# A change to a kernel

A Trainium2 kernel in Tile. Each change is traced through the code before it is run; then its result is given, and at the end why.

## The inputs

From the reference program:

~~~python
kernel_name = 'mk_conv_preact_d2_conv_nchw256_27b024'
~~~

The reference program's inputs, by name, type and shape:

~~~text
x: float32 [8, 256, 64, 64]
L0_conv_w1: float32 [32, 256]
L0_conv_b1: float32 [32]
L0_conv_w2: float32 [32, 256]
L0_conv_b2: float32 [32]
L0_conv_w3: float32 [256, 256]
L0_conv_b3: float32 [256]
L0_conv_bn1_g: float32 [320]
L0_conv_bn1_b: float32 [320]
L0_conv_bn1_m: float32 [320]
L0_conv_bn1_v: float32 [320]
L0_conv_cw1: float32 [32, 320]
L0_conv_bn2_g: float32 [32]
L0_conv_bn2_b: float32 [32]
L0_conv_bn2_m: float32 [32]
L0_conv_bn2_v: float32 [32]
L0_conv_cw2: float32 [288, 32]
L0_conv_cb2: float32 [288]
L1_conv_Wq: float32 [256, 256]
L1_conv_bq: float32 [256]
L1_conv_Wk: float32 [256, 256]
L1_conv_bk: float32 [256]
L1_conv_Wv: float32 [256, 256]
L1_conv_bv: float32 [256]
L1_conv_Wp: float32 [64, 2]
L1_conv_bp: float32 [64]
L1_conv_Wfc: float32 [2304, 256]
L1_conv_w1: float32 [256, 1, 3, 3]
L1_conv_w2: float32 [256, 1, 3, 3]
L1_conv_rate1: float32 []
L1_conv_rate2: float32 []
~~~

## The kernel

This version passes the check below.

~~~python
from contextlib import ExitStack
import numpy as np
import concourse.bass as bass
import concourse.tile as tile
from concourse import mybir
from concourse.masks import make_identity
from concourse._compat import with_exitstack
F32 = mybir.dt.float32
BF16 = mybir.dt.bfloat16
AF = mybir.ActivationFunctionType
ALU = mybir.AluOpType
AX = mybir.AxisListType
PSUM = bass.MemoryType.PSUM
DRAM = bass.MemoryType.DRAM
P = 128
C = 256
NCT = C // P
H = W = 64
HW = H * W
R = 8
BAND = R * W
NB = H // R
GN_EPS = 1e-5
BN_EPS = 1e-5
REL = 32
KK = 9
NG = P // REL
NTAP = KK * NCT
KT = (NTAP + NG - 1) // NG
HP = W + 2
HR = R + 2
HEADS = 4
HD = C // HEADS
KA = 7
PAD = KA // 2
WP = W + 2 * PAD
TQ = 8
NT = W // TQ
NQ = TQ * TQ
RP = R + 2 * PAD
KW = TQ + 2 * PAD
NKEY = KW * KW
CHUNK = R * KW
NPROB = 2 * CHUNK
KPIECE = R // 2
NEG = -1.0e30
AHEAD = NB + 3
AHEAD0 = 2 * NB + 4
STEPS = NCT * NT // 2
CB3, CBQ, CBK, CBP, CWP0, CWP1, CW1, CW2, CBV, CB2 = 0, 1, 2, 3, 4, 5, 6, 15, 24, 25
NCHAN = 34
PG, PB, PM, PV, PB21, PG2, PB2, PM2, PV2 = 0, 3, 6, 9, 12, 13, 14, 15, 16
NPAR = 17
RLOC, RR1, RR2 = 0, WP, WP + 1
NROW = WP + 2
def taps(first, last, i, j):
    r0, r1 = max(first, 1 - i), min(last, H + 1 - i)
    return r0, r1, max(0, 1 - j), min(W, W + 1 - j)
@with_exitstack
def conv_layers_kernel(ctx: ExitStack, tc: tile.TileContext, ins: dict, out: bass.AP):
    nc = tc.nc
    x_in = ins["x"]
    B = x_in.shape[0]
    const = ctx.enter_context(tc.tile_pool(name="const", bufs=1))
    def x_tile(name):
        return w0.tile([P, NCT, BAND], F32, tag="x", name=name, bufs=6)
    def load_x(b, i, use):
        t = x_tile(f"x_{use}_{b}_{i}")
        nc.sync.dma_start(
            out=t, in_=x_in[b].rearrange("(t p) n -> p t n", p=P)[:, :, i * BAND : (i + 1) * BAND]
        )
        return t
    def load(name, shape, src=None):
        t = const.tile(shape, F32, name=f"c_{name}")
        nc.scalar.dma_start(out=t, in_=ins[name] if src is None else src)
        return t
    gmat = load("gmat", [P, P])
    par = load("par", [P, NPAR])
    chan = load("chan", [P, NCT, NCHAN], ins["chan"].rearrange("(t p) n -> p t n", p=P))
    rowp = load("rowp", [P, NROW], ins["rowp"].partition_broadcast(P))
    w12 = load("w12", [P, NCT, P], ins["w12"].rearrange("(t p) n -> p t n", p=P))
    w3 = load("w3", [P, NCT, C], ins["w3"].rearrange("(t p) n -> p t n", p=P))
    c1 = load("c1", [P, 3, P])
    c2 = load("c2", [P, KT, P])
    wq = load("wq", [P, NCT, C], ins["wq"].rearrange("(t p) n -> p t n", p=P))
    wk = load("wk", [P, NCT, C], ins["wk"].rearrange("(t p) n -> p t n", p=P))
    wv = load("wv", [P, NCT, C], ins["wv"].rearrange("(t p) n -> p t n", p=P))
    wfc = const.tile([P, NCT, KK - 1, C], F32, name="c_wfc")
    wfc_in = ins["wfc"].rearrange("(t p) k n -> p t k n", p=P)
    nc.scalar.dma_start(out=wfc, in_=wfc_in[:, :, : KK - 1])
    ident = const.tile([P, P], F32, name="ident")
    make_identity(nc, ident)
    identb = const.tile([P, NQ], BF16, name="identb")
    maskb = const.tile([P, NKEY], BF16, name="maskb")
    with tc.tile_pool(name="setup", bufs=1) as setup:
        mask32 = setup.tile([P, NQ + NKEY], F32, name="mask32")
        nc.scalar.dma_start(out=mask32, in_=ins["mask"])
        nc.vector.tensor_copy(identb, mask32[:, :NQ])
        nc.vector.tensor_copy(maskb, mask32[:, NQ:])
    probs = [const.tile([P, 2, NPROB], F32, name=f"prob_{i}") for i in range(3)]
    for t in probs:
        nc.gpsimd.memset(t, 0.0)
    def rstd_(out_, var, eps):
        nc.vector.tensor_scalar(out_, var, eps, None, ALU.add)
        nc.scalar.activation(out_, out_, AF.Sqrt)
        nc.vector.reciprocal(out_, out_)
    bn1s = const.tile([P, 3], F32, name="bn1s")
    bn1b = const.tile([P, 3], F32, name="bn1b")
    bn2s = const.tile([P, 1], F32, name="bn2s")
    bn2b = const.tile([P, 1], F32, name="bn2b")
    for s, t, g, b_, m, v, n, p in (
        (bn1s, bn1b, PG, PB, PM, PV, 3, P),
        (bn2s, bn2b, PG2, PB2, PM2, PV2, 1, P),
    ):
        rstd_(s, par[:p, v : v + n], BN_EPS)
        nc.vector.tensor_mul(s, s, par[:p, g : g + n])
        nc.vector.tensor_mul(t, s, par[:p, m : m + n])
        nc.vector.tensor_sub(t, par[:p, b_ : b_ + n], t)
    with tc.tile_pool(name="last", bufs=1) as setup:
        last = setup.tile([P, NCT, 1, C], F32, name="last")
        nc.scalar.dma_start(out=last, in_=wfc_in[:, :, KK - 1 :])
        for kt in range(NCT):
            nc.vector.tensor_sub(wfc[:, kt], wfc[:, kt], last[:, kt].to_broadcast([P, KK - 1, C]))
    bq = const.tile([P, NCT], F32, name="bq")
    for ct in range(NCT):
        nc.vector.tensor_scalar(bq[:, ct : ct + 1], chan[:, ct, CBQ : CBQ + 1], HD**-0.5, None, ALU.mult)
    rate1, rate2 = rowp[:, RR1 : RR1 + 1], rowp[:, RR2 : RR2 + 1]
    nc.vector.tensor_scalar(wv, wv, rate1, None, ALU.mult)
    bv = const.tile([P, NCT], F32, name="bv")
    for ct in range(NCT):
        nc.vector.tensor_mul(bv[:, ct : ct + 1], chan[:, ct, CBV : CBV + 1], rate1)
    loc = rowp[:, RLOC : RLOC + WP]
    pecol = const.tile([P, WP], F32, name="pecol")
    perow = const.tile([P, WP], F32, name="perow")
    nc.vector.tensor_scalar(
        pecol, loc, chan[:, 0, CWP0 : CWP0 + 1], chan[:, 0, CBP : CBP + 1], ALU.mult, ALU.add
    )
    nc.vector.tensor_scalar(perow, loc, chan[:, 0, CWP1 : CWP1 + 1], None, ALU.mult)
    stat = ctx.enter_context(tc.tile_pool(name="stat", bufs=2))
    w0 = ctx.enter_context(tc.tile_pool(name="l0", bufs=2))
    w1 = ctx.enter_context(tc.tile_pool(name="l1", bufs=2))
    ps = ctx.enter_context(tc.tile_pool(name="ps", bufs=1, space=PSUM))
    dram = ctx.enter_context(tc.tile_pool(name="dram", bufs=3 * NB, space=DRAM))
    def bn_stats(st, xt, ct, i):
        nc.vector.bn_stats(st[:, ct, i, :], xt[:, ct, :])
    class Image:
        def __init__(self):
            self.x2, self.x3, self.h2, self.xc, self.x1 = {}, {}, {}, {}, {}
            self.yp, self.vc, self.vt, self.xr, self.pe = {}, {}, {}, {}, {}
            self.qb, self.kb, self.hid, self.sums = {}, {}, {}, {}
    images = [Image() for b in range(B)]
    place, later = [0], []
    def after(n, f):
        later.append((place[0] + n, f))
    def advance():
        place[0] += 1
        ready = [f for p, f in later if p <= place[0]]
        later[:] = [d for d in later if d[0] > place[0]]
        for f in ready:
            f()
    def gn_affine(st, name, done):
        mv = stat.tile([P, NCT, 2], F32, name=f"mv_{name}", tag="mv")
        for ct in range(NCT):
            nc.vector.bn_aggr(mv[:, ct, :], st[:, ct, :, :])
        mean, var = mv[:, :, 0], mv[:, :, 1]
        gm = stat.tile([P, NCT], F32, name=f"gm_{name}", tag="gm")
        d = stat.tile([P, NCT], F32, name=f"d_{name}", tag="d")
        sc = stat.tile([P, NCT], F32, name=f"sc_{name}", tag="sc")
        bi = stat.tile([P, NCT], F32, name=f"bi_{name}", tag="bi")
        def group_means(v, k):
            pg = ps.tile([P, NCT], F32, name=f"pg_{name}_{k}", tag="gen", bufs=5)
            nc.tensor.matmul(pg, gmat, v, start=True, stop=True)
            return pg
        def a1():
            pg = group_means(mean, 0)
            after(1, lambda: a2(pg))
        def a2(pg):
            nc.vector.tensor_copy(gm, pg)
            nc.vector.tensor_sub(d, mean, gm)
            nc.vector.tensor_mul(d, d, d)
            nc.vector.tensor_add(d, d, var)
            after(2, a3)
        def a3():
            pg = group_means(d, 1)
            after(1, lambda: a4(pg))
        def a4(pg):
            nc.vector.tensor_scalar(sc, pg, GN_EPS, None, ALU.add)
            after(1, a5)
        def a5():
            nc.scalar.activation(sc, sc, AF.Sqrt)
            after(2, a6)
        def a6():
            nc.vector.reciprocal(sc, sc)
            nc.vector.scalar_tensor_tensor(bi, gm, -1.0, sc, ALU.mult, ALU.mult)
            done(sc, bi)
        after(2, a1)
    def first_stats(b, i):
        im = images[b]
        if i == 0:
            im.st0 = stat.tile([P, NCT, NB, 6], F32, tag="st", name=f"st0_{b}")
        x = load_x(b, i, "s")
        def take():
            for ct in range(NCT):
                bn_stats(im.st0, x, ct, i)
        after(8, take)
    def scaled_weights(b):
        im = images[b]
        def scale(sc, bi):
            im.w12s = w0.tile([P, NCT, P], F32, tag="w12s", name=f"w12s_{b}", bufs=1)
            im.w3s = w0.tile([P, NCT, C], F32, tag="w3s", name=f"w3s_{b}", bufs=1)
            for kt in range(NCT):
                nc.vector.tensor_scalar(im.w12s[:, kt], w12[:, kt], sc[:, kt : kt + 1], None, ALU.mult)
                nc.vector.tensor_scalar(im.w3s[:, kt], w3[:, kt], sc[:, kt : kt + 1], None, ALU.mult)
            after(2, lambda: through(bi))
        def through(bi):
            pb = ps.tile([P, 1 + NCT], F32, tag="gen", name=f"pb_{b}", bufs=5)
            for m, w in enumerate((w12, w3[:, :, :P], w3[:, :, P:])):
                for kt in range(NCT):
                    nc.tensor.matmul(
                        pb[:, m : m + 1], w[:, kt], bi[:, kt : kt + 1], start=(kt == 0), stop=(kt == NCT - 1)
                    )
            after(1, lambda: biases(pb))
        def biases(pb):
            im.bias = w0.tile([P, 1 + NCT], F32, tag="bias", name=f"bias_{b}")
            nc.vector.tensor_add(im.bias[:, 0:1], pb[:, 0:1], par[:, PB21 : PB21 + 1])
            for ct in range(NCT):
                nc.vector.tensor_add(
                    im.bias[:, 1 + ct : 2 + ct], pb[:, 1 + ct : 2 + ct], chan[:, ct, CB3 : CB3 + 1]
                )
        gn_affine(im.st0, f"a{b}", scale)
    def small_maps(b, i):
        im = images[b]
        p12 = ps.tile([P, R, W], F32, tag="gen", name=f"p12_{b}_{i}", bufs=5)
        for kt in range(NCT):
            nc.tensor.matmul(p12, im.w12s[:, kt, :], im.xc[i][:, kt, :], start=(kt == 0), stop=(kt == NCT - 1))
        t = im.x2[i] = w0.tile([P, HR, W], F32, tag="x2", name=f"x2_{b}_{i}", bufs=3)
        bias = im.bias
        for q, (dst, src) in enumerate(((1, 0), (0, 0), (0, 1))):
            n = W - (q != 1)
            s = slice(32 * q, 32 * q + 32)
            nc.scalar.activation(
                t[s, 1 : 1 + R, dst : dst + n], p12[s, :, src : src + n], AF.Identity, bias=bias[s, 0:1]
            )
        nc.scalar.activation(t[96:128, 0:R, :], p12[96:128], AF.Identity, bias=bias[96:128, 0:1])
        nc.scalar.activation(t[0:32, 1 : 1 + R, 0:1], p12[0:32, :, 1:2], AF.Identity, bias=bias[0:32, 0:1])
        nc.scalar.activation(
            t[64:96, 1 : 1 + R, W - 1 : W], p12[64:96, :, W - 2 : W - 1], AF.Identity, bias=bias[64:96, 0:1]
        )
        if i == 0:
            nc.gpsimd.tensor_copy(t[0:96, 0, :], t[0:96, 2, :])
        else:
            nc.gpsimd.tensor_copy(t[0:96, 0, :], im.x2[i - 1][0:96, R, :])
            nc.gpsimd.tensor_copy(im.x2[i - 1][0:96, R + 1, :], t[0:96, 1, :])
        if i == NB - 1:
            nc.gpsimd.tensor_copy(t[0:96, R + 1, :], t[0:96, R - 1, :])
    def value_maps(b, i, mt):
        im = images[b]
        if mt == 0:
            t = im.x3[i] = w0.tile([P, NCT, HR, HP], F32, tag="x3", name=f"x3_{b}_{i}", bufs=3)
            nc.gpsimd.memset(t[:, :, :, 0:1], 0.0)
            nc.gpsimd.memset(t[:, :, :, HP - 1 : HP], 0.0)
            if i == 0:
                nc.gpsimd.memset(t[:, :, 0, 1 : 1 + W], 0.0)
            if i == NB - 1:
                nc.gpsimd.memset(t[:, :, HR - 1, 1 : 1 + W], 0.0)
        t = im.x3[i]
        p3 = ps.tile([P, R, W], F32, tag="gen", name=f"p3_{b}_{i}_{mt}", bufs=5)
        for kt in range(NCT):
            nc.tensor.matmul(
                p3, im.w3s[:, kt, mt * P : (mt + 1) * P], im.xc[i][:, kt, :],
                start=(kt == 0), stop=(kt == NCT - 1),
            )
        nc.scalar.activation(t[:, mt, 1 : 1 + R, 1 : 1 + W], p3, AF.Identity, bias=im.bias[:, 1 + mt : 2 + mt])
        if mt == NCT - 1 and i:
            nc.gpsimd.tensor_copy(t[:, :, 0, 1 : 1 + W], im.x3[i - 1][:, :, R, 1 : 1 + W])
            nc.gpsimd.tensor_copy(im.x3[i - 1][:, :, HR - 1, 1 : 1 + W], t[:, :, 1, 1 : 1 + W])
    def hidden_maps(b, i):
        im = images[b]
        hids = []
        def hidden(t):
            n = P if t == 0 else 96
            hid = w0.tile([P, R, W], F32, tag="hid", name=f"hid_{b}_{i}_{t}")
            nc.scalar.activation(
                hid[:n], im.x2[i][:n, t : t + R, :], AF.Relu, bias=bn1b[:n, t : t + 1], scale=bn1s[:n, t : t + 1]
            )
            hids.append(hid)
        def conv(t):
            n = P if t == 0 else 96
            if t == 0:
                im.ph = ps.tile([P, BAND], F32, tag="gen", name=f"ph_{b}_{i}", bufs=5)
            nc.tensor.matmul(im.ph, c1[:n, t, :], hids[t][:n], start=(t == 0), stop=(t == 2))
        def relu():
            im.h2[i] = w0.tile([P, BAND], F32, tag="h2", name=f"h2_{b}_{i}")
            nc.scalar.activation(im.h2[i], im.ph, AF.Relu, bias=bn2b, scale=bn2s)
        hidden(0)
        hidden(1)
        after(2, lambda: conv(0))
        after(3, lambda: conv(1))
        after(3, lambda: hidden(2))
        after(5, lambda: conv(2))
        after(6, relu)
    def tap_weights(b, i, s, alone):
        im = images[b]
        todo = []
        for g in range(min(NG, NTAP - NG * s)):
            k, ct = divmod(NG * s + g, NCT)
            q = slice(g * REL, (g + 1) * REL)
            pw = ps.tile([P, R, W], F32, tag="gen", name=f"pw_{b}_{i}_{ct}_{k}", bufs=5)
            nc.tensor.matmul(pw, c2[q, s, :], im.h2[i][q, :], start=True, stop=True)
            todo.append((k, ct, pw))
        def products(todo):
            for k, ct, pw in todo:
                vector = alone and ct
                if k:
                    prod = w0.tile([P, R, W], F32, tag="prod", name=f"prod_{b}_{i}_{ct}_{k}", bufs=4)
                elif vector:
                    prod = im.sums[ct] = ps.tile([P, R, W], F32, tag="acc", name=f"sum_{b}_{i}_{ct}")
                else:
                    prod = im.sums[ct] = w0.tile([P, R, W], F32, tag="sum", name=f"sum_{b}_{i}_{ct}", bufs=2)
                nc.vector.scalar_tensor_tensor(
                    prod, pw, chan[:, ct, CB2 + k : CB2 + k + 1],
                    im.x3[i][:, ct, k // 3 : k // 3 + R, k % 3 : k % 3 + W], ALU.add, ALU.mult,
                )
                total = im.sums[ct]
                engine = nc.vector if vector else nc.gpsimd
                if k:
                    engine.tensor_add(total, total, prod)
                if k == KK - 1:
                    xb = im.xc[i][:, ct, :]
                    engine.tensor_add(xb, total.rearrange("p r c -> p (r c)"), xb)
                    after(7, lambda ct=ct: take(ct))
        def take(ct):
            if i == 0 and ct == 0:
                im.st1 = stat.tile([P, NCT, NB, 6], F32, tag="st1", name=f"st1_{b}")
            bn_stats(im.st1, im.xc[i], ct, i)
            if ct == NCT - 1:
                t = im.x1[i] = dram.tile([P, NCT, BAND], F32, tag="x1", name=f"x1_{b}_{i}")
                nc.sync.dma_start(out=t, in_=im.xc[i])
        after(1, lambda: products(todo[:2]))
        if todo[2:]:
            after(2, lambda: products(todo[2:]))
    def norm_rows(b):
        im = images[b]
        def keep(sc, bi):
            im.sc, im.bi = sc, bi
        gn_affine(im.st1, f"b{b}", keep)
    def load_rows(b, i):
        im = images[b]
        yp = im.yp[i] = w1.tile([P, NCT, RP, WP], F32, tag="yp", name=f"yp_{b}_{i}", bufs=3)
        x1 = {j: im.x1[j].rearrange("p t (r c) -> p t r c", r=R) for j in range(max(i - 1, 0), min(i + 2, NB))}
        for ct in range(NCT):
            nc.sync.dma_start(out=yp[:, ct, PAD : PAD + R, PAD : PAD + W], in_=x1[i][:, ct])
            if i:
                nc.sync.dma_start(out=yp[:, ct, :PAD, PAD : PAD + W], in_=x1[i - 1][:, ct, R - PAD :])
            if i < NB - 1:
                nc.sync.dma_start(out=yp[:, ct, PAD + R :, PAD : PAD + W], in_=x1[i + 1][:, ct, :PAD])
    def normalise(b, i, ct):
        im = images[b]
        yp = im.yp[i]
        a = PAD if i == 0 else 0
        z = PAD + R if i == NB - 1 else RP
        v = yp[:, ct, a:z, PAD : PAD + W]
        nc.scalar.activation(v, v, AF.Identity, bias=im.bi[:, ct : ct + 1], scale=im.sc[:, ct : ct + 1])
        if ct < NCT - 1:
            return
        e = PAD + W - 1
        for d in range(1, PAD + 1):
            nc.gpsimd.tensor_copy(yp[:, :, a:z, PAD - d : PAD - d + 1], yp[:, :, a:z, PAD + d : PAD + d + 1])
            nc.gpsimd.tensor_copy(yp[:, :, a:z, e + d : e + d + 1], yp[:, :, a:z, e - d : e - d + 1])
        for d in range(1, PAD + 1):
            if i == 0:
                nc.gpsimd.tensor_copy(yp[:, :, PAD - d, :], yp[:, :, PAD + d, :])
            if i == NB - 1:
                nc.gpsimd.tensor_copy(yp[:, :, z - 1 + d, :], yp[:, :, z - 1 - d, :])
    def values(b, j, ct):
        im = images[b]
        yp, first = (im.yp[j], 0) if j < NB else (im.yp[j - 1], R)
        nr = min(R, WP - j * R)
        vc = im.vc[j, ct] = w1.tile([P, NT, CHUNK], F32, tag="vc", name=f"vc_{b}_{j}_{ct}")
        for a in range(0, nr, KPIECE):
            m = min(KPIECE, nr - a)
            pv = ps.tile([P, KPIECE, WP], F32, tag="gen", name=f"pv_{b}_{j}_{ct}_{a}", bufs=5)
            for kt in range(NCT):
                nc.tensor.matmul(
                    pv[:, :m], wv[:, kt, ct * P : (ct + 1) * P], yp[:, kt, first + a : first + a + m, :],
                    start=(kt == 0), stop=(kt == NCT - 1),
                )
            v = pv[:, :m, :KW]
            nc.scalar.copy(
                vc[:, :, a * KW : (a + m) * KW].rearrange("p t (r c) -> p t r c", c=KW),
                bass.AP(v.tensor, v.offset, [v.ap[0], (TQ, NT), v.ap[1], v.ap[2]]),
            )
    def value_tile(b, j, u):
        im = images[b]
        n = min(R, WP - j * R) * KW
        pvt = ps.tile([CHUNK, 2, C], F32, tag="gen", name=f"pvt_{b}_{j}_{u}", bufs=5)
        for g in range(2):
            for ct in range(NCT):
                nc.tensor.transpose(pvt[:n, g, ct * P : (ct + 1) * P], im.vc[j, ct][:, 2 * u + g, :n], ident)
        vt = im.vt[j, u] = w1.tile([CHUNK, 2, C], F32, tag="vt", name=f"vt_{b}_{j}_{u}", bufs=9)
        nc.scalar.copy(vt[:n], pvt[:n])
    def position(b, i):
        a = 0 if i == 0 else i * R + 2 * PAD
        n = (i + 1) * R + 2 * PAD - a
        pe = images[b].pe[i] = w1.tile([P, KW, WP], F32, tag="pe", name=f"pe_{b}_{i}", bufs=1)
        nc.gpsimd.tensor_add(
            pe[:, :n],
            pecol.unsqueeze(1).to_broadcast([P, n, WP]),
            perow[:, a : a + n].unsqueeze(2).to_broadcast([P, n, WP]),
        )
    def queries(b, i, ct):
        im = images[b]
        nm = f"{b}_{i}_{ct}"
        kb = im.kb[i, ct] = w1.tile([P, KW, WP], F32, tag="kb", name=f"kb_{nm}", bufs=3)
        if i:
            nc.gpsimd.tensor_copy(kb[:, : 2 * PAD], im.kb[i - 1, ct][:, R:])
        qb = im.qb[i, ct] = w1.tile([P, NT, TQ, TQ], F32, tag="qb", name=f"qb_{nm}")
        pq = ps.tile([P, R, W], F32, tag="gen", name=f"pq_{nm}", bufs=5)
        for kt in range(NCT):
            nc.tensor.matmul(
                pq, wq[:, kt, ct * P : (ct + 1) * P], im.yp[i][:, kt, PAD : PAD + R, PAD : PAD + W],
                start=(kt == 0), stop=(kt == NCT - 1),
            )
        nc.scalar.activation(
            qb.rearrange("p t r c -> p r t c"), pq.rearrange("p r (t c) -> p r t c", c=TQ),
            AF.Identity, bias=bq[:, ct : ct + 1], scale=HD**-0.5,
        )
    def keys(b, i, ct):
        im = images[b]
        first = 2 * PAD if i else 0
        kb, pe = im.kb[i, ct], im.pe[i]
        for a in range(first, KW, KPIECE):
            n = min(KPIECE, KW - a)
            pk = ps.tile([P, KPIECE, WP], F32, tag="gen", name=f"pk_{b}_{i}_{ct}_{a}", bufs=5)
            for kt in range(NCT):
                nc.tensor.matmul(
                    pk[:, :n], wk[:, kt, ct * P : (ct + 1) * P], im.yp[i][:, kt, a : a + n, :],
                    start=(kt == 0), stop=(kt == NCT - 1),
                )
            nc.vector.scalar_tensor_tensor(
                kb[:, a : a + n].rearrange("p r c -> p (r c)"), pk[:, :n].rearrange("p r c -> p (r c)"),
                chan[:, ct, CBK : CBK + 1], pe[:, a - first : a - first + n].rearrange("p r c -> p (r c)"),
                ALU.add, ALU.add,
            )
    half = [slice(0, HD), slice(HD, P)]
    turn = [0]
    def score_tile(nm):
        return ps.tile([P, 2, 512], F32, tag="sco", name=f"sco_{nm}")
    def scores(b, i, ct, m):
        im = images[b]
        qb, kb = im.qb[i, ct], im.kb[i, ct]
        nm = f"{b}_{i}_{ct}_{m}"
        sco = score_tile(nm)
        for t in range(2):
            for h in range(2):
                nc.tensor.matmul(sco[half[t], h, :NKEY], identb[half[h]], maskb[half[h]], start=True, stop=False)
        for t in range(2):
            for h in range(2):
                c0 = (2 * m + t) * TQ
                nc.tensor.matmul(
                    sco[half[t], h, :NKEY], qb[half[h], 2 * m + t].rearrange("p r c -> p (r c)"),
                    kb[half[h], :, c0 : c0 + KW], start=False, stop=True,
                )
        nmax = w1.tile([P, 2], F32, tag="nmax", name=f"nmax_{nm}", bufs=4)
        nc.vector.tensor_reduce(nmax, sco[:, :, :NKEY], AX.X, ALU.max, negate=True)
        return sco, nmax
    def exponentials(nm, sco, nmax):
        prob = probs[turn[0] % len(probs)]
        turn[0] += 1
        tot = w1.tile([P, 2], F32, tag="tot", name=f"tot_{nm}", bufs=4)
        for h in range(2):
            nc.scalar.activation(
                prob[:, h, :NKEY], sco[:, h, :NKEY], AF.Exp, bias=nmax[:, h : h + 1], accum_out=tot[:, h : h + 1]
            )
        return prob, tot
    def probabilities(prob, tot):
        nc.vector.reciprocal(tot, tot)
        for h in range(2):
            nc.scalar.activation(prob[:, h, :NKEY], prob[:, h, :NKEY], AF.Copy, scale=tot[:, h : h + 1])
    def transposed(nm, prob):
        ptp = ps.tile([CHUNK, 2, 2, P], F32, tag="gen", name=f"ptp_{nm}", bufs=5)
        for h in range(2):
            for ch in range(2):
                nc.tensor.transpose(ptp[:, h, ch], prob[:, h, ch * CHUNK : (ch + 1) * CHUNK], ident)
        pt = w1.tile([CHUNK, 2, 2, P], F32, tag="pt", name=f"pt_{nm}")
        nc.scalar.copy(pt, ptp)
        return pt
    def weighted_values(b, i, ct, m, pt, sco):
        im = images[b]
        po = sco[:, 0, 256 : 256 + 2 * NQ].rearrange("p (r c) -> p r c", r=R)
        for t in range(2):
            for ch in range(2):
                n = min(R, WP - (i + ch) * R) * KW
                for h in range(2):
                    nc.tensor.matmul(
                        po[half[h], :, t * TQ : (t + 1) * TQ],
                        im.vt[i + ch, m][:n, t, (2 * ct + h) * HD : (2 * ct + h + 1) * HD],
                        pt[:n, h, ch, t * NQ : (t + 1) * NQ],
                        start=(ch == 0), stop=(ch == 1),
                    )
        return po
    def add_values(b, i, ct, m, po):
        x = images[b].xr[i][:, ct].rearrange("p (r c) -> p r c", r=R)[:, :, 2 * m * TQ : 2 * (m + 1) * TQ]
        nc.vector.scalar_tensor_tensor(x, po, bv[:, ct : ct + 1], x, ALU.add, ALU.add)
    def depthwise_begin(b, i, ct):
        im = images[b]
        r0 = i * R
        nm = f"{b}_{i}_{ct}"
        yp = im.yp[i]
        lo, hi = (r0 + 1 if i else 0), min(r0 + R + 1, H)
        hid = im.hid[i, ct] = w1.tile([P, R + 2, W], F32, tag="hid1", name=f"hid1_{nm}", bufs=3)
        if i:
            nc.scalar.copy(hid[:, 0:2], im.hid[i - 1, ct][:, R : R + 2])
        for ra0, rb0 in ((lo, lo + 1), (lo + 1, hi)) if i == 0 else ((lo, hi),):
            acc = ps.tile([P, R, W], F32, tag="acc", name=f"acc1_{nm}_{ra0}")
            nc.scalar.activation(
                acc[:, : rb0 - ra0], yp[:, ct, PAD + ra0 - r0 : PAD + rb0 - r0, PAD : PAD + W], AF.Copy,
                scale=chan[:, ct, CW1 + 4 : CW1 + 5],
            )
            def tap(k, acc=acc, ra0=ra0, rb0=rb0):
                ra, rb, ca, cb = taps(ra0, rb0, k // 3, k % 3)
                o = acc[:, ra - ra0 : rb - ra0, ca:cb]
                dr, dc = k // 3 - 1 + PAD - r0, k % 3 - 1 + PAD
                nc.vector.scalar_tensor_tensor(
                    o, yp[:, ct, ra + dr : rb + dr, ca + dc : cb + dc],
                    chan[:, ct, CW1 + k : CW1 + k + 1], o, ALU.mult, ALU.add,
                )
            def relu(acc=acc, ra0=ra0, rb0=rb0):
                nc.scalar.activation(hid[:, ra0 - r0 + 1 : rb0 - r0 + 1, :], acc[:, : rb0 - ra0], AF.Relu)
            ks = [k for k in range(KK) if k != 4 and taps(ra0, rb0, k // 3, k % 3)[0] < taps(ra0, rb0, k // 3, k % 3)[1]]
            if rb0 < hi:
                for k in ks:
                    tap(k)
                relu()
        return [lambda k=k: tap(k) for k in ks], relu
    def depthwise_middle(b, i, ct):
        r0 = i * R
        hid = images[b].hid[i, ct]
        acc = ps.tile([P, R, W], F32, tag="acc", name=f"acc2_{b}_{i}_{ct}")
        nc.scalar.activation(acc, hid[:, 1 : R + 1, :], AF.Copy, scale=chan[:, ct, CW2 + 4 : CW2 + 5])
        def tap(k):
            ra, rb, ca, cb = taps(r0, r0 + R, k // 3, k % 3)
            o = acc[:, ra - r0 : rb - r0, ca:cb]
            dr, dc = k // 3 - r0, k % 3 - 1
            nc.vector.scalar_tensor_tensor(
                o, hid[:, ra + dr : rb + dr, ca + dc : cb + dc],
                chan[:, ct, CW2 + k : CW2 + k + 1], o, ALU.mult, ALU.add,
            )
        return [lambda k=k: tap(k) for k in range(KK) if k != 4], acc
    def depthwise_end(b, i, ct, acc):
        oc = w1.tile([P, BAND], F32, tag="oc", name=f"oc_{b}_{i}_{ct}")
        nc.scalar.activation(oc, acc.rearrange("p r c -> p (r c)"), AF.Copy, scale=rate2)
        return oc
    def branch_weights(b, i, ct, m, j, ex):
        pf = ps.tile([P, R, W], F32, tag="gen", name=f"pf_{b}_{i}_{ct}_{m}_{j}", bufs=5)
        for kt in range(NCT):
            nc.tensor.matmul(
                pf, wfc[:, kt, 2 * m + j, ct * P : (ct + 1) * P],
                images[b].yp[i][:, kt, PAD : PAD + R, PAD : PAD + W],
                start=(kt == 0), stop=(kt == NCT - 1),
            )
        nc.scalar.activation(ex[:, j].rearrange("p (r c) -> p r c", r=R), pf, AF.Exp)
    def dynamic_sum(b, i, ct, ex, oc):
        tot = ex[:, 1]
        xr = images[b].xr[i]
        nc.gpsimd.tensor_add(tot, tot, ex[:, 0])
        rec = w1.tile([P, BAND], F32, tag="rec", name=f"rec_{b}_{i}_{ct}", bufs=1)
        n = BAND // 2
        def quotient():
            nc.vector.tensor_scalar(tot, tot, 1.0, 1.0e37, ALU.add, ALU.min)
            nc.vector.reciprocal(rec[:, :n], tot[:, :n])
            after(2, second)
        def second():
            nc.vector.reciprocal(rec[:, n:], tot[:, n:])
            after(2, weigh)
        def weigh():
            nc.gpsimd.tensor_mul(tot, tot, rec)
            nc.gpsimd.tensor_mul(oc, oc, tot)
            nc.gpsimd.tensor_add(xr[:, ct], xr[:, ct], oc)
            if ct == NCT - 1:
                after(6, store)
        def store():
            nc.sync.dma_start(
                out=out[b].rearrange("(t p) n -> p t n", p=P)[:, :, i * BAND : (i + 1) * BAND], in_=xr
            )
        after(5, quotient)
    def beside(g, s):
        b, i = divmod(g, NB)
        bn, inx = divmod(g + 1, NB)
        mid, end = [], []
        if g >= 0:
            if s == 2:
                mid.append(lambda: queries(b, i, 1))
            if s == 3:
                mid.append(lambda: keys(b, i, 1))
        if 0 <= g + 1 < B * NB:
            if s == 5:
                mid.append(lambda: position(bn, inx))
            if s == 6:
                mid.append(lambda: queries(bn, inx, 0))
            if s == 7:
                mid.append(lambda: keys(bn, inx, 0))
        if g >= 0 and i < NB - 1:
            if s in (4, 5):
                mid.append(lambda: values(b, i + 2, s - 4))
            if s in (6, 7):
                end.append(lambda: value_tile(b, i + 2, s - 6))
        if g > 0 and i and s in (0, 1):
            mid.append(lambda: value_tile(b, i + 1, s + 2))
        if i == NB - 1 and 0 <= b + 1 < B:
            if s in (4, 5):
                mid.append(lambda: values(b + 1, 0, s - 4))
            if s in (6, 7):
                end.append(lambda: value_tile(b + 1, 0, 2 * s - 12))
                end.append(lambda: value_tile(b + 1, 0, 2 * s - 11))
        if g >= 0 and i == 0:
            if s == 0:
                mid += [lambda: values(b, 1, 0), lambda: values(b, 1, 1), lambda: value_tile(b, 1, 0)]
                end.append(lambda: value_tile(b, 1, 1))
            if s == 1:
                mid += [lambda: value_tile(b, 1, 2), lambda: value_tile(b, 1, 3)]
        nxt = [(b, i + 2, 0)] if g >= 0 and i + 2 < NB else []
        if i == NB - 1 and 0 <= b + 1 < B:
            nxt = [(b + 1, 0, 0), (b + 1, 1, 1)]
        for bb, ii, d in nxt:
            if s == d:
                end.append(lambda bb=bb, ii=ii: load_rows(bb, ii))
            if s in (d + 1, d + 2):
                end.append(lambda bb=bb, ii=ii, d=d: normalise(bb, ii, s - d - 1))
        if 0 <= g + AHEAD < B * NB:
            bq_, iq = divmod(g + AHEAD, NB)
            if s == 0:
                mid.append(lambda: small_maps(bq_, iq))
                end.append(lambda: value_maps(bq_, iq, 0))
            if s == 1:
                mid.append(lambda: value_maps(bq_, iq, 1))
        if 0 <= g + AHEAD - 1 < B * NB:
            bp_, ip = divmod(g + AHEAD - 1, NB)
            if s == 1:
                mid.append(lambda: hidden_maps(bp_, ip))
            if s >= STEPS - KT:
                end.append(lambda: tap_weights(bp_, ip, s - STEPS + KT, g < -1))
        return mid, end
    def steer(g, s):
        b, i = divmod(g, NB)
        if s == 2 and i == NB - 2 and 0 <= b + 1 < B:
            norm_rows(b + 1)
        n = g + AHEAD + 1
        if s == 2 and n % NB == 0 and 0 < n < B * NB:
            scaled_weights(n // NB)
        if s == 3 and g + AHEAD0 < B * NB:
            first_stats(*divmod(g + AHEAD0, NB))
        if s == 5 and 0 <= g + 1 < B * NB:
            bn, inx = divmod(g + 1, NB)
            xr = images[bn].xr[inx] = x_tile(f"xr_{bn}_{inx}")
            nc.sync.dma_start(out=xr, in_=images[bn].x1[inx])
        if s == 6 and 0 <= g + 1 + AHEAD < B * NB:
            bn, inx = divmod(g + 1 + AHEAD, NB)
            images[bn].xc[inx] = load_x(bn, inx, "c")
    with tc.manual_schedule():
        for r in range(AHEAD0 - AHEAD):
            first_stats(*divmod(r, NB))
            for _ in range(8):
                advance()
        images[0].xc[0] = load_x(0, 0, "c")
        scaled_weights(0)
        for _ in range(20):
            advance()
        before = conv = None
        for g in range(-AHEAD, B * NB):
            b, i = divmod(g, NB)
            for s in range(STEPS):
                ct, m = divmod(s, NT // 2)
                mid, end = beside(g, s)
                steer(g, s)
                if g >= 0:
                    nm = f"{b}_{i}_{ct}_{m}"
                    sco, nmax = scores(b, i, ct, m)
                    if before is not None:
                        pt = transposed(nm, before[-1])
                    prob, tot = exponentials(nm, sco, nmax)
                advance()
                if g >= 0:
                    ex, exb = w1.tile([P, 2, BAND], F32, tag="ex", name=f"ex_{nm}", bufs=3), ex if m else None
                    branch_weights(b, i, ct, m, 0, ex)
                    probabilities(prob, tot)
                    if m in (0, 2):
                        todo = list(conv[0])
                    for _ in range(2):
                        todo.pop(0)()
                advance()
                for f in mid:
                    f()
                advance()
                if g >= 0:
                    for _ in range(2 if m % 2 == 0 else len(todo)):
                        todo.pop(0)()
                    if before is not None:
                        add_values(*before[:-1], weighted_values(*before[:-1], pt, sco))
                    before = (b, i, ct, m, prob)
                advance()
                if g >= 0:
                    branch_weights(b, i, ct, m, 1, ex)
                    if exb is not None:
                        after(4, lambda ex=ex, exb=exb: nc.gpsimd.tensor_add(ex, ex, exb))
                    if m == 1:
                        conv[1]()
                        conv = depthwise_middle(b, i, ct)
                    if m == NT // 2 - 1:
                        oc = depthwise_end(b, i, ct, conv[1])
                        after(4, lambda a=(b, i, ct, ex, oc): dynamic_sum(*a))
                if s % 4 == 3 and 0 <= (g * NCT + ct + 1) < B * NB * NCT:
                    gn, cn = divmod(g * NCT + ct + 1, NCT)
                    conv = depthwise_begin(*divmod(gn, NB), cn)
                advance()
                for f in end:
                    f()
                advance()
        sco = score_tile("end")
        add_values(*before[:-1], weighted_values(*before[:-1], transposed("end", before[-1]), sco))
        for _ in range(40):
            advance()
def _layout(inputs):
    a = {k.replace("L0_conv_", "a_").replace("L1_conv_", "b_"): np.asarray(v) for k, v in inputs.items()}
    f = np.float32
    arr = {"x": a["x"].reshape(a["x"].shape[0], C, HW)}
    arr["w12"] = np.concatenate([a["a_w2"].T] * 3 + [a["a_w1"].T], axis=1)
    arr["w3"] = a["a_w3"].T
    def branch(v):
        o = np.zeros((P, 3) + v.shape[1:], f)
        u = v[REL:].reshape((REL, 3, 3) + v.shape[1:])
        o[:96] = np.moveaxis(u, 2, 0).reshape((96, 3) + v.shape[1:])
        o[96:, 0] = v[:REL]
        return o
    arr["c1"] = np.concatenate([branch(a["a_cw1"].T)] * NG, axis=-1)
    par = np.zeros((P, NPAR), f)
    for at, n in ((PG, "g"), (PB, "b"), (PM, "m"), (PV, "v")):
        par[:, at : at + 3] = branch(a[f"a_bn1_{n}"])
    par[:, PB21] = np.concatenate([a["a_b2"]] * 3 + [a["a_b1"]])
    for at, n in ((PG2, "g"), (PB2, "b"), (PM2, "m"), (PV2, "v")):
        par[:, at] = np.tile(a[f"a_bn2_{n}"], NG)
    arr["par"] = par
    c2 = np.repeat(a["a_cw2"].reshape(REL, KK, REL), C // REL, axis=0).transpose(2, 1, 0)
    c2 = np.append(c2.reshape(REL, NTAP, P), np.zeros((REL, NG * KT - NTAP, P), f), axis=1)
    arr["c2"] = np.concatenate([c2[:, g::NG] for g in range(NG)])
    chan = np.zeros((C, NCHAN), f)
    chan[:, CB3] = a["a_b3"]
    chan[:, CB2 : CB2 + KK] = np.repeat(a["a_cb2"].reshape(REL, KK), C // REL, axis=0)
    chan[:, CBQ] = a["b_bq"]
    chan[:, CBK] = a["b_bk"]
    chan[:, CBV] = a["b_bv"]
    chan[:, CBP] = np.tile(a["b_bp"], HEADS)
    chan[:, CWP0 : CWP0 + 2] = np.tile(a["b_Wp"], (HEADS, 1))
    chan[:, CW1 : CW1 + KK] = a["b_w1"].reshape(C, KK)
    chan[:, CW2 : CW2 + KK] = a["b_w2"].reshape(C, KK)
    arr["chan"] = chan
    arr["wq"], arr["wk"], arr["wv"] = a["b_Wq"].T, a["b_Wk"].T, a["b_Wv"].T
    arr["wfc"] = a["b_Wfc"].reshape(C, KK, C)[:, [0, 1, 2, 3, 5, 6, 7, 8, 4]].transpose(2, 1, 0)
    loc = np.pad(np.linspace(-1.0, 1.0, W, dtype=f), PAD, mode="reflect")
    arr["rowp"] = np.concatenate(
        [loc, a["b_rate1"].reshape(1), a["b_rate2"].reshape(1)]
    )
    arr["gmat"] = np.kron(np.eye(P // 8, dtype=f), np.full((8, 8), 0.125, f))
    q, k = np.arange(NQ), np.arange(NKEY)
    dr = k[None] // KW - q[:, None] // TQ
    dc = k[None] % KW - q[:, None] % TQ
    inside = (dr >= 0) & (dr < KA) & (dc >= 0) & (dc < KA)
    mask = np.concatenate([np.eye(NQ, dtype=f), np.where(inside, 0.0, NEG).astype(f)], axis=1)
    arr["mask"] = np.tile(mask, (2, 1))
    return {n: np.ascontiguousarray(v) for n, v in arr.items()}
def kernel(**inputs):
    import concourse.bacc as bacc
    from concourse.bass_utils import run_bass_kernel_spmd
    arrays = _layout(inputs)
    nc = bacc.Bacc("TRN2", target_bir_lowering=False, num_devices=1)
    aps = {
        n: nc.dram_tensor(f"in_{n}", a.shape, mybir.dt.from_np(a.dtype), kind="ExternalInput").ap()
        for n, a in arrays.items()
    }
    shape = arrays["x"].shape
    out = nc.dram_tensor("out_x", shape, F32, kind="ExternalOutput").ap()
    with tile.TileContext(nc) as tc:
        conv_layers_kernel(tc, aps, out)
    r = run_bass_kernel_spmd(nc, [{f"in_{n}": a for n, a in arrays.items()}], core_ids=[0])
    return r.results[0]["out_x"].reshape(shape[0], C, H, W)
~~~

## The check

Each version is built for the chip and then run in the instruction-level simulator with its race detector on. The run must end, and the outputs must be finite and agree with the reference within bounds. A version can fail by a data race, a semaphore race, a deadlock, NaN or inf, wrong values, a read of memory that it has not written, or a refusal by the build. The simulator fills memory that was never written with NaN and refuses most reads of bytes that still belong to an earlier tile. Tile gives a tile its slot at its first write; tiles of one tag take their slots in the order in which the code first writes them, while other ready work may be reordered; a deadlock over slots is found when the kernel is built.

## Change 1, to the kernel above

~~~diff
--- before.py
+++ after.py
@@ -44,9 +44,10 @@
 NPROB = 2 * CHUNK
 KPIECE = R // 2
 NEG = -1.0e30
-AHEAD = NB + 3
-AHEAD0 = 2 * NB + 4
+AHEAD = NB + 4
+AHEAD0 = AHEAD + NB + 1
 STEPS = NCT * NT // 2
+TAPS_AT = (2, 3, 4, 6, 7)
 CB3, CBQ, CBK, CBP, CWP0, CWP1, CW1, CW2, CBV, CB2 = 0, 1, 2, 3, 4, 5, 6, 15, 24, 25
 NCHAN = 34
 PG, PB, PM, PV, PB21, PG2, PB2, PM2, PV2 = 0, 3, 6, 9, 12, 13, 14, 15, 16
@@ -62,17 +63,21 @@
     x_in = ins["x"]
     B = x_in.shape[0]
     const = ctx.enter_context(tc.tile_pool(name="const", bufs=1))
-    def x_tile(name):
-        return w0.tile([P, NCT, BAND], F32, tag="x", name=name, bufs=6)
+    def x_tile(use, b, i):
+        bufs = {"xs": 1, "xc": 4, "xr": 2}[use]
+        return w0.tile([P, NCT, BAND], F32, tag=use, name=f"{use}_{b}_{i}", bufs=bufs)
     def load_x(b, i, use):
-        t = x_tile(f"x_{use}_{b}_{i}")
+        t = x_tile(use, b, i)
         nc.sync.dma_start(
             out=t, in_=x_in[b].rearrange("(t p) n -> p t n", p=P)[:, :, i * BAND : (i + 1) * BAND]
         )
         return t
-    def load(name, shape, src=None):
+    late = []
+    def load(name, shape, src=None, now=True):
         t = const.tile(shape, F32, name=f"c_{name}")
-        nc.scalar.dma_start(out=t, in_=ins[name] if src is None else src)
+        late.append(lambda: nc.scalar.dma_start(out=t, in_=ins[name] if src is None else src))
+        if now:
+            late.pop()()
         return t
     gmat = load("gmat", [P, P])
     par = load("par", [P, NPAR])
@@ -82,21 +87,15 @@
     w3 = load("w3", [P, NCT, C], ins["w3"].rearrange("(t p) n -> p t n", p=P))
     c1 = load("c1", [P, 3, P])
     c2 = load("c2", [P, KT, P])
-    wq = load("wq", [P, NCT, C], ins["wq"].rearrange("(t p) n -> p t n", p=P))
-    wk = load("wk", [P, NCT, C], ins["wk"].rearrange("(t p) n -> p t n", p=P))
-    wv = load("wv", [P, NCT, C], ins["wv"].rearrange("(t p) n -> p t n", p=P))
-    wfc = const.tile([P, NCT, KK - 1, C], F32, name="c_wfc")
+    wq = load("wq", [P, NCT, C], ins["wq"].rearrange("(t p) n -> p t n", p=P), now=False)
+    wk = load("wk", [P, NCT, C], ins["wk"].rearrange("(t p) n -> p t n", p=P), now=False)
+    wv = load("wv", [P, NCT, C], ins["wv"].rearrange("(t p) n -> p t n", p=P), now=False)
     wfc_in = ins["wfc"].rearrange("(t p) k n -> p t k n", p=P)
-    nc.scalar.dma_start(out=wfc, in_=wfc_in[:, :, : KK - 1])
+    wfc = load("wfc", [P, NCT, KK - 1, C], wfc_in[:, :, : KK - 1], now=False)
     ident = const.tile([P, P], F32, name="ident")
     make_identity(nc, ident)
     identb = const.tile([P, NQ], BF16, name="identb")
     maskb = const.tile([P, NKEY], BF16, name="maskb")
-    with tc.tile_pool(name="setup", bufs=1) as setup:
-        mask32 = setup.tile([P, NQ + NKEY], F32, name="mask32")
-        nc.scalar.dma_start(out=mask32, in_=ins["mask"])
-        nc.vector.tensor_copy(identb, mask32[:, :NQ])
-        nc.vector.tensor_copy(maskb, mask32[:, NQ:])
     probs = [const.tile([P, 2, NPROB], F32, name=f"prob_{i}") for i in range(3)]
     for t in probs:
         nc.gpsimd.memset(t, 0.0)
@@ -116,16 +115,10 @@
         nc.vector.tensor_mul(s, s, par[:p, g : g + n])
         nc.vector.tensor_mul(t, s, par[:p, m : m + n])
         nc.vector.tensor_sub(t, par[:p, b_ : b_ + n], t)
-    with tc.tile_pool(name="last", bufs=1) as setup:
-        last = setup.tile([P, NCT, 1, C], F32, name="last")
-        nc.scalar.dma_start(out=last, in_=wfc_in[:, :, KK - 1 :])
-        for kt in range(NCT):
-            nc.vector.tensor_sub(wfc[:, kt], wfc[:, kt], last[:, kt].to_broadcast([P, KK - 1, C]))
     bq = const.tile([P, NCT], F32, name="bq")
     for ct in range(NCT):
         nc.vector.tensor_scalar(bq[:, ct : ct + 1], chan[:, ct, CBQ : CBQ + 1], HD**-0.5, None, ALU.mult)
     rate1, rate2 = rowp[:, RR1 : RR1 + 1], rowp[:, RR2 : RR2 + 1]
-    nc.vector.tensor_scalar(wv, wv, rate1, None, ALU.mult)
     bv = const.tile([P, NCT], F32, name="bv")
     for ct in range(NCT):
         nc.vector.tensor_mul(bv[:, ct : ct + 1], chan[:, ct, CBV : CBV + 1], rate1)
@@ -141,6 +134,20 @@
     w1 = ctx.enter_context(tc.tile_pool(name="l1", bufs=2))
     ps = ctx.enter_context(tc.tile_pool(name="ps", bufs=1, space=PSUM))
     dram = ctx.enter_context(tc.tile_pool(name="dram", bufs=3 * NB, space=DRAM))
+    def layer1_loads():
+        mask32 = w1.tile([P, NQ + NKEY], F32, tag="oc", name="mask32")
+        last = w1.tile([P, NCT, 1, C], F32, tag="rec", name="last", bufs=1)
+        nc.scalar.dma_start(out=mask32, in_=ins["mask"])
+        for f in late:
+            f()
+        nc.scalar.dma_start(out=last, in_=wfc_in[:, :, KK - 1 :])
+        def first():
+            nc.vector.tensor_copy(identb, mask32[:, :NQ])
+            nc.vector.tensor_copy(maskb, mask32[:, NQ:])
+            nc.vector.tensor_scalar(wv, wv, rate1, None, ALU.mult)
+        def difference(kt):
+            nc.vector.tensor_sub(wfc[:, kt], wfc[:, kt], last[:, kt].to_broadcast([P, KK - 1, C]))
+        return [first, lambda: difference(0), lambda: difference(1)]
     def bn_stats(st, xt, ct, i):
         nc.vector.bn_stats(st[:, ct, i, :], xt[:, ct, :])
     class Image:
@@ -194,11 +201,11 @@
             nc.vector.scalar_tensor_tensor(bi, gm, -1.0, sc, ALU.mult, ALU.mult)
             done(sc, bi)
         after(2, a1)
-    def first_stats(b, i):
+    def first_stats(b, i, use="xs"):
         im = images[b]
         if i == 0:
             im.st0 = stat.tile([P, NCT, NB, 6], F32, tag="st", name=f"st0_{b}")
-        x = load_x(b, i, "s")
+        x = load_x(b, i, use)
         def take():
             for ct in range(NCT):
                 bn_stats(im.st0, x, ct, i)
@@ -233,7 +240,7 @@
         p12 = ps.tile([P, R, W], F32, tag="gen", name=f"p12_{b}_{i}", bufs=5)
         for kt in range(NCT):
             nc.tensor.matmul(p12, im.w12s[:, kt, :], im.xc[i][:, kt, :], start=(kt == 0), stop=(kt == NCT - 1))
-        t = im.x2[i] = w0.tile([P, HR, W], F32, tag="x2", name=f"x2_{b}_{i}", bufs=3)
+        t = im.x2[i] = w0.tile([P, HR, W], F32, tag="x2", name=f"x2_{b}_{i}", bufs=2)
         bias = im.bias
         for q, (dst, src) in enumerate(((1, 0), (0, 0), (0, 1))):
             n = W - (q != 1)
@@ -293,12 +300,12 @@
             im.h2[i] = w0.tile([P, BAND], F32, tag="h2", name=f"h2_{b}_{i}")
             nc.scalar.activation(im.h2[i], im.ph, AF.Relu, bias=bn2b, scale=bn2s)
         hidden(0)
-        hidden(1)
-        after(2, lambda: conv(0))
-        after(3, lambda: conv(1))
-        after(3, lambda: hidden(2))
-        after(5, lambda: conv(2))
-        after(6, relu)
+        after(2, lambda: hidden(1))
+        after(3, lambda: conv(0))
+        after(4, lambda: hidden(2))
+        after(5, lambda: conv(1))
+        after(7, lambda: conv(2))
+        after(8, relu)
     def tap_weights(b, i, s, alone):
         im = images[b]
         todo = []
@@ -310,24 +317,26 @@
             todo.append((k, ct, pw))
         def products(todo):
             for k, ct, pw in todo:
-                vector = alone and ct
-                if k:
+                vector = alone and ct and k <= KK // 2
+                fresh = k == 0 or alone and ct and k == KK // 2 + 1
+                if not fresh:
                     prod = w0.tile([P, R, W], F32, tag="prod", name=f"prod_{b}_{i}_{ct}_{k}", bufs=4)
                 elif vector:
-                    prod = im.sums[ct] = ps.tile([P, R, W], F32, tag="acc", name=f"sum_{b}_{i}_{ct}")
+                    prod = im.sums[ct] = ps.tile([P, R, W], F32, tag="acc", name=f"sum_{b}_{i}_{ct}_{k}")
                 else:
-                    prod = im.sums[ct] = w0.tile([P, R, W], F32, tag="sum", name=f"sum_{b}_{i}_{ct}", bufs=2)
+                    prod = im.sums[ct] = w0.tile([P, R, W], F32, tag="sum", name=f"sum_{b}_{i}_{ct}_{k}", bufs=2)
                 nc.vector.scalar_tensor_tensor(
                     prod, pw, chan[:, ct, CB2 + k : CB2 + k + 1],
                     im.x3[i][:, ct, k // 3 : k // 3 + R, k % 3 : k % 3 + W], ALU.add, ALU.mult,
                 )
                 total = im.sums[ct]
                 engine = nc.vector if vector else nc.gpsimd
-                if k:
+                if not fresh:
                     engine.tensor_add(total, total, prod)
-                if k == KK - 1:
+                if k == KK - 1 or vector and k == KK // 2:
                     xb = im.xc[i][:, ct, :]
                     engine.tensor_add(xb, total.rearrange("p r c -> p (r c)"), xb)
+                if k == KK - 1:
                     after(7, lambda ct=ct: take(ct))
         def take(ct):
             if i == 0 and ct == 0:
@@ -634,12 +643,10 @@
                 end.append(lambda: value_maps(bq_, iq, 0))
             if s == 1:
                 mid.append(lambda: value_maps(bq_, iq, 1))
-        if 0 <= g + AHEAD - 1 < B * NB:
-            bp_, ip = divmod(g + AHEAD - 1, NB)
-            if s == 1:
-                mid.append(lambda: hidden_maps(bp_, ip))
-            if s >= STEPS - KT:
-                end.append(lambda: tap_weights(bp_, ip, s - STEPS + KT, g < -1))
+        if 0 <= g + AHEAD - 1 < B * NB and s == 4:
+            end.append(lambda: hidden_maps(*divmod(g + AHEAD - 1, NB)))
+        if 0 <= g + AHEAD - 2 < B * NB and s in TAPS_AT:
+            end.append(lambda: tap_weights(*divmod(g + AHEAD - 2, NB), TAPS_AT.index(s), g < 0))
         return mid, end
     def steer(g, s):
         b, i = divmod(g, NB)
@@ -652,17 +659,19 @@
             first_stats(*divmod(g + AHEAD0, NB))
         if s == 5 and 0 <= g + 1 < B * NB:
             bn, inx = divmod(g + 1, NB)
-            xr = images[bn].xr[inx] = x_tile(f"xr_{bn}_{inx}")
+            xr = images[bn].xr[inx] = x_tile("xr", bn, inx)
             nc.sync.dma_start(out=xr, in_=images[bn].x1[inx])
         if s == 6 and 0 <= g + 1 + AHEAD < B * NB:
             bn, inx = divmod(g + 1 + AHEAD, NB)
-            images[bn].xc[inx] = load_x(bn, inx, "c")
+            images[bn].xc[inx] = load_x(bn, inx, "xc")
     with tc.manual_schedule():
         for r in range(AHEAD0 - AHEAD):
-            first_stats(*divmod(r, NB))
+            first_stats(*divmod(r, NB), ("xc", "xr", "xc", "xs")[r % 4])
             for _ in range(8):
                 advance()
-        images[0].xc[0] = load_x(0, 0, "c")
+        images[0].xc[0] = load_x(0, 0, "xc")
+        for n, f in enumerate(layer1_loads()):
+            after(4 * STEPS * (3 + n), f)
         scaled_weights(0)
         for _ in range(20):
             advance()
@@ -693,10 +702,10 @@
                     f()
                 advance()
                 if g >= 0:
+                    if before is not None:
+                        add_values(*before[:-1], weighted_values(*before[:-1], pt, sco))
                     for _ in range(2 if m % 2 == 0 else len(todo)):
                         todo.pop(0)()
-                    if before is not None:
-                        add_values(*before[:-1], weighted_values(*before[:-1], pt, sco))
                     before = (b, i, ct, m, prob)
                 advance()
                 if g >= 0:
~~~

### Trace

**Step 1. The diff in order.**
- `AHEAD` goes 11 to 12. `AHEAD0` goes 20 to 21. `TAPS_AT` is new.
- Tag `x` (6 slots) splits into `xs` 1, `xc` 4, `xr` 2.
- `load` gains `late`; the wq, wk, wv and wfc DMAs are deferred. The `setup` and `last` pools go, and so does the early scaling of `wv`.
- `layer1_loads` borrows w1 tags `oc` and `rec`, and returns three delayed functions.
- `first_stats` takes `use`. `x2` goes 3 to 2 slots. The `hidden_maps` delays change.
- `products`: the alone ct=1 sum is split at k=4/5 between PSUM `acc` and SBUF `sum`.
- `beside`: hidden at s=4, taps one band later, alone is `g < 0`.
- `steer` and the preloop use the new tags. `add_values` moves ahead of the taps.

**Step 2. Space, in bytes per partition, padded to 32.**
- const: gmat 512, par 96, chan 288, rowp 288, w12 1024, w3 2048, c1 1536, c2 (KT=5) 2560, wq/wk/wv 6144, wfc 16384, ident 512, identb 128, maskb 416, probs 5376, bn 128, bq/bv 64, pecol/perow 576. Sum 38080.
- stat: 320+768+768 = 1856.
- w0: x tags 28672, w12s/w3s 3072, bias 64, x2 5120, x3 15840, hid 4096, h2 4096, prod 8192, sum 4096. Sum 73248.
- w1: yp 23520, vc 7168, vt 18432, pe 3936, kb 11808, qb 4096, nmax/tot 256, pt 4096, hid1 7680, oc 4096, ex 12288, rec 2048. Sum 99424.

The total is 212608. "SBUF — State Buffer" in the Trainium skill leaves about 208 KiB, so only a few hundred bytes remain. It fits, narrowly. mask32 (1040) fits an `oc` slot and `last` (2048) equals `rec`. PSUM is gen 5 + acc 1 + sco 2 = 8 banks, unchanged.

**Step 3. Do deferred weights arrive before use?** `late.pop()()` pops the entry just appended, since every `now=True` load precedes wq. The four late loads run in `layer1_loads`. The delays are 96, 128 and 160 advances; the preloop spends 20 of them and each g takes 48. `first` lands in g=-11, the differences in g=-10 and about s=7 of g=-10. The first reader of `wv` is `values(b + 1, 0, ...)` at g=-1, s=4; `wq` is read at g=-1, s=6; `identb` and `wfc` at g=0. Real `oc` and `rec` tiles begin at g=0. Everything is written first, under the same names.

**Step 4. x tags.** In the preloop r=0..8 each `take` is due at +8 and eight advances follow, so each tile is read before the next load. The single `xs` tile in steady state lives 8 advances of 48. For band n, `xc` loads at g=n-13, s=6. Its last access is `take`: taps at g=n-10, s=7 end, products at +1, take at +8, which is the first advance of s=1 in g=n-9. Tile n+4 loads at g=n-9, s=6, so four slots hold. `xr` for band g is created in g-1, s=5; its store falls 19 advances after s=7 phase 5, in g+1, s=2. The tile two later is created in g+1, s=5. Names such as `xc_0_0` now occur twice; loop tiles take their variable's name by default, so names repeat already.

**Step 5. Statistics.** Preloop bands 0..8, then g=-12 gives 9: no gap. `scaled_weights(1)` runs at g=-5, s=2; band 15 was loaded at g=-6, s=3 and taken 8 advances later. The old w12s is last read at g=-5, s=0, and w3s at s=1. The chain takes 12 advances, done before g=-4. `norm_rows(b + 1)` at i=6, s=2 needs band g+9, whose `take` is at g, s=1. One step to spare. `sc`/`bi` order is a0, a1, b0, a2, b1: b0 is last used at g=5, s=2 and replaced at g=6.

**Step 6. x2, hid, h2, x3.** Band n: small_maps g=n-12, its halo from n+1 at g=n-11, s=0, hidden at g=n-11, s=4. The last read is at +4, in s=5. x2[n+2] is first written at g=n-10, s=0, so two slots are enough. For hid: conv(0) at +3 frees a slot before hidden(2) at +4. h2[n] is written at s=6 of n-11 and read through s=7 of n-10; h2[n+2] comes at n-9, s=6. x3[n] has its last product at the final advance of g=n-10; x3[n+3] is written in g=n-9, s=0. All close.

**Step 7. PSUM gen, five slots.** Could `ph` hold its slot too long? It is written at +3, after phase 2 of s=5, and read at +8, after phase 1 of s=6. Between come two `pv`, one `pf` and one `ptp`: four tiles. The fifth, phase 2's `pf`, follows `relu`, so even strict rotation works.

At a scaling step, pg1 is written after phase 5 of s=2, four `pw` follow in phase 6, then a4 reads pg1 before `ptp`. Likewise `pb` after phase 5 of s=3 precedes four `pw`, and `biases` is queued ahead of products. Five live, never six.

**Step 8. Split sum.** Tap t=1 (k=0, ct=1) is at s=2 and makes `acc`. t=9 (k=4) is at s=4, adds the PSUM total to `xb` on Vector, and ends `acc` by +1. t=11 (k=5) is fresh: a new SBUF `sum`, so its GpSimd adds touch no PSUM. k=8 adds the rest to `xb`, giving all nine products once. For ct=0 the expressions give 0 or False, as before.

Does `acc` collide at g=-1, now alone? `depthwise_begin` first runs at g=-1, s=7 phase 5; the sum left `acc` at s=4 end. At g≥0 `vector` is false. `sum` holds two live tiles at most, ct=0 and ct=1, both ended before the next band's s=2. Vector reads one PSUM tensor per instruction here. small_maps and value_maps read `xc` at g=n-12, before the partial add.

**Step 9. Moved add_values.** `pt` and `sco` come from phase 1 of the same step. The taps touch `acc`, `yp`, `hid`; add_values touches `sco` and `xr`. They are independent, and `todo` is popped the same number of times. The matmuls into `po` keep their start flags, and the score reads precede them.

**Step 10. Weighing.** No fault was found. The narrowest points are the few hundred spare bytes of SBUF and the gen tag. The riskiest new access is the x2 tile with two slots, closed by `hidden_maps` at `s == 4` coming before small_maps of band n+2. The forecast is that the run ends with right values; the leftover risk is a build refusal for space.

Verdict before the run: it passes the check (chance of passing: 85 in 100).

### Result

The version passed the check. It also gave the right result on a Trainium2 chip.

## Why change 1 passed

A near version deadlocked:

~~~text
DeadlockException: Deadlock detected!
Tile h2_1_2_1737 (needed by I-1738, InstActivation from kernel.py::301) is waiting for a slot of tag 'h2' of pool 'l0' (bufs=1); all of that tag's slots are held by h2_1_1_1546.
Tile pvt_0_0_3_1813 (needed by I-1814, InstMatmult from kernel.py::408) is waiting for a slot of tag 'gen' of pool 'ps' (bufs=5); all of that tag's slots are held by ph_1_2_1718, pq_0_0_0_1741, pvt_0_0_0_1745, pvt_0_0_1_1752, pvt_0_0_2_1806.
If the tiles on a line above must be live at the same time, raise bufs= for their tag or give some of them another tag.
  line 791, in kernel: with tile.TileContext(nc) as tc:
~~~

From that version to this one:

~~~diff
--- before.py
+++ after.py
@@ -202,9 +202,9 @@
             done(sc, bi)
         after(2, a1)
-    def first_stats(b, i):
+    def first_stats(b, i, use="xs"):
         im = images[b]
         if i == 0:
             im.st0 = stat.tile([P, NCT, NB, 6], F32, tag="st", name=f"st0_{b}")
-        x = load_x(b, i, "xs")
+        x = load_x(b, i, use)
         def take():
             for ct in range(NCT):
@@ -298,5 +298,5 @@
             nc.tensor.matmul(im.ph, c1[:n, t, :], hids[t][:n], start=(t == 0), stop=(t == 2))
         def relu():
-            im.h2[i] = w0.tile([P, BAND], F32, tag="h2", name=f"h2_{b}_{i}", bufs=1)
+            im.h2[i] = w0.tile([P, BAND], F32, tag="h2", name=f"h2_{b}_{i}")
             nc.scalar.activation(im.h2[i], im.ph, AF.Relu, bias=bn2b, scale=bn2s)
         hidden(0)
@@ -667,5 +667,5 @@
     with tc.manual_schedule():
         for r in range(AHEAD0 - AHEAD):
-            first_stats(*divmod(r, NB))
+            first_stats(*divmod(r, NB), ("xc", "xr", "xc", "xs")[r % 4])
             for _ in range(8):
                 advance()
~~~

The most breakable place is the lifetime of `h2`. `hidden_maps` is queued at the end of `s == 4` and `relu` runs at `after(8, relu)`, the first advance of `s=6`. `TAPS_AT = (2, 3, 4, 6, 7)` reads the previous band's `h2` through `s=7`. Two `h2` tiles therefore overlap.

The line that keeps this right is `im.h2[i] = w0.tile([P, BAND], F32, tag="h2", ...)` without `bufs=`, which takes the two slots of pool `l0`. The near version wrote `bufs=1`.

Its message fits g=-1. `h2_1_2`, needed by InstActivation I-1738, waits on `h2_1_1`, whose last `pw` matmuls are written after `value_tile(0, 0, 3)` at `s=7`. That tile, `pvt_0_0_3`, waits for `gen`. One holder is `ph_1_2`, which the blocked `relu` must read. The others, `pq_0_0_0` and three `pvt`, are drained by ScalarE instructions written after that `relu`. The message does not print the PE and ScalarE order; it follows from the code and is the likely closing of the cycle.

The deciding rule is in the message: a tile waits while every slot of its tag is held. The kernel before the change issued `relu` and all taps of a band within one g, so its lifetimes did not overlap.

The trace in hindsight. Step 6 decided it: `h2[n]` is "written at s=6 of n-11 and read through s=7 of n-10", and h2[n+2] comes at n-9, which recounts correctly.

Step 4 is false where it says "loop tiles take their variable's name by default, so names repeat already". These tiles carry explicit names. The build accepting `xc_0_0` twice settles that doubt.

The byte total 212608 and the `after` counts recount correctly. The result settles the space doubt.

Step 7 examined `ph` and the scaling steps but not `s=6` and `s=7` of g=-1, where the near version stuck. Step 10 named x2 as riskiest; the run shown broke on h2. A near version with x2 at fewer slots was not run.

To carry over. When a change moves a producer or its readers across band boundaries, recount for each tag the last read of band n against the first write of band n+1, and check that the slot count covers the overlap. Include PSUM tiles that a blocked instruction on an in-order engine would keep held.
